# A change to a kernel

A Trainium2 kernel in raw Bass. Each change is traced through the code before it is run; then its result is given, and at the end why.

## The inputs

From the reference program:

~~~python
kernel_name = 'mk_xattn_ffn_d1_seqx_r4_8e1ab7'
~~~

The reference program's inputs, by name, type and shape:

~~~text
x: float32 [64, 256, 256]
ctx_1024: float32 [64, 120, 256]
L0_xattn_Wq: float32 [256, 256]
L0_xattn_bq: float32 [256]
L0_xattn_Wk: float32 [256, 256]
L0_xattn_bk: float32 [256]
L0_xattn_Wv: float32 [256, 256]
L0_xattn_bv: float32 [256]
L0_xattn_ln_gamma: float32 [256]
L0_xattn_ln_beta: float32 [256]
L0_ffn_gate_w: float32 [16, 256]
L0_ffn_expert_w: float32 [16, 256, 256]
L0_ffn_expert_b: float32 [16, 256]
~~~

## The kernel

This version passes the check below. Parts that the changes do not touch are left out, as marked.

~~~python
from contextlib import ExitStack
import concourse.bass as bass
from concourse import mybir
F32 = mybir.dt.float32
F32R = mybir.dt.float32r
BF16 = mybir.dt.bfloat16
I32 = mybir.dt.int32
U32 = mybir.dt.uint32
ALU = mybir.AluOpType
ACT = mybir.ActivationFunctionType
AX_X = mybir.AxisListType.X
P = 128
NB, S, D = 64, 256, 256
SC = 120
NH = 16
E = 16
NT = S // P
KC = D // P
TOK = NB * S
SCALE = (D // NH) ** -0.5
EPS = 1e-5
W0_COL, W1_COL, S_COL, ID_COL, POS_COL, RANK_COL, E0_COL, E1_COL = range(D, D + 8)
ROW = D + 8
FULL = D + ROW
PAD = P
REGION = TOK + 2 * PAD
TILES = TOK // P + E
SPARE = E // 2 * REGION
ROWS = SPARE + E * P
PAD_ID = TOK
OUT_ROWS = TOK + 2 * E * P
DUMP = TILES * P
LEAD, FILLS, FACTS = 12, 48, 8
V = 16
PAIRS = V // 2
# ... lines 36 to 42 stand in the diff
class Batch:
    def __init__(self, c):
        self.c = c
    def __sub__(self, n):
        return Batch(self.c - n)
    def __add__(self, n):
        return Batch(self.c + n)
    def exists(self):
        return 0 <= self.c < NB
    def times(self, k, plus=0):
        return k * self.c + plus
# ... lines 54 to 57 left out
def settle(eng, passed):
    eng.sem_inc(passed, 1)
def dense_steps(step, low, high):
    for s in range(low, high):
        step(Batch(s))
def expert_bodies(eng, body, k, peel_first=0, peel_last=0):
    for i in range(peel_first):
        body(k, i)
    with eng.Fori(peel_first, TRIPS - peel_last) as i:
        body(k, i)
    for i in range(TRIPS - peel_last, TRIPS):
        body(k, i)
def pair_number(k, i, j):
    return i * PAIRS + (k * TRIPS * PAIRS + j)
def slot_uses(k, i, j, each, plus=0):
# ... lines 73 to 78 stand in the diff
        half = int(isinstance(i, int) and i * V >= P)
        row = (column * 2 + k) * 2 + half
        low = V - count if count > V // 2 else 0
        eng.load(regs[low:low + count], table[row:row + 1, bass.ds(i * V - half * P + low, count)])
        return [nc.snap(r, min_val=0, max_val=max_val) for r in regs[low:low + count]]
    return read
def build(nc, x, ctx_t, wkv_t, wq_t, gate_t, we_t, bkv, be, bq, gamma, beta, out):
    bins = [nc.dram_tensor("bins0", [ROWS, ROW], F32, kind="Internal").ap(),
            nc.dram_tensor("bins1", [DUMP + 2 * E * P, FULL], F32, kind="Internal").ap()]
    be_dram = nc.dram_tensor("be_dram", [3, E * D], BF16, kind="Internal").ap()
    def parts_as_rows(dram):
        return dram.rearrange("n (p m) -> p n m", p=P)
    with ExitStack() as ctx:
# ... lines 92 to 95 left out
        def sem(name):
            return ctx.enter_context(nc.semaphore(name))
        ident = sb("ident", [P, P])
        ones_row = sb("ones_row", [1, P])
        ones_bf = sb("ones_bf", [P, P], BF16)
        minus_ones = sb("minus_ones", [P, P])
        before = sb("before", [P, P], BF16)
        not_before = sb("not_before", [P, P], BF16)
        head_mask = sb("head_mask", [P, KC, P])
        iota_e = sb("iota_e", [P, E])
        id_step = sb("id_step", [P, NT], I32)
# ... lines 107 to 119 left out
        idle = sb("idle", [P, 2 * D], BF16)
# ... lines 121 to 158 left out
        cnt_i = sb("cnt_i", [P, 2, E], I32)
        tiles_i = sb("tiles_i", [P, 2, E], I32)
# ... lines 161 to 167 left out
        table = sb("table", [8, P], I32)
        base1 = sb("base1", [P, E])
        marks = sb("marks", [P, 2, 4, E])
        base_of = sb("base_of", [P, 4])
        row_in = sb("row_in", [P, V, FULL])
        row_flat = row_in[:].rearrange("p v r -> p (v r)")
        wkv = row_flat[:, 0:4 * D].rearrange("p (c n) -> p c n", c=KC)
        be_rows = row_flat[:, 4 * D:4 * D + E * D // 2].bitcast(BF16)
        put_at = sb("put_at", [P, V], I32)
        row_head = sb("row_head", [P, RB, 2, KC, P], F32R)
        row_rest = sb("row_rest", [P, RB, 2, KC, P], F32R)
        y = xh[:].rearrange("p a t d -> p (a t) d")[:, 0:V]
        ps_ht = ps("ps_ht", [P, KC, NT, P])
        ps_kv = ps("ps_kv", [P, 2 * D])
        ps_q = [ps(f"ps_q{n}", [P, 512]) for n in range(KC)]
        ps_mg = ps("ps_mg", [P, 512])
        ps_att = ps("ps_att", [P, NT, D])
        ps_h2t = ps("ps_h2t", [P, KC, NT, P])
        ps_rank = ps("ps_rank", [P, 512])
        ktv = ps_mg[:, 0:D]
        logits = ps_mg[:, D:D + NT * E].rearrange("p (t e) -> p t e", e=E)
        rank = ps_rank[:, 0:NT * 2 * E].rearrange("p (t c e) -> p t c e", t=NT, e=E)
        ps_rt = [ps_ht, ps_h2t] + [b[:].rearrange("p (t c n) -> p t c n", t=2, c=KC) for b in (ps_mg, ps_rank)]
        ps_y = [ps_att] + [b[:].rearrange("p (t d) -> p t d", t=2) for b in (ps_q[1], ps_kv, ps_q[0])]
        YB = len(ps_y)
        ps_fold = ps_ht[:].rearrange("p c t n -> p (c t n)")
        s_w = [sem(f"weights{n}_loaded") for n in range(4)]
        s_we = [sem(f"expert_weights_loaded{n}") for n in range(WE_PIECES)]
        s_whead = sem("weight_heads_ready")
        s_wrest = sem("weight_rests_ready")
        s_whalf = sem("weight_halves_added")
        s_wsum = sem("weight_column_sums_ready")
        s_fold = sem("weights_with_bias_ready")
        s_gsum = sem("gate_column_sums_ready")
        s_gfold = sem("gate_weights_centred")
        s_be_in = sem("expert_bias_loaded")
        s_const = sem("pool_constants_made")
        s_step = sem("pool_step_done")
        s_passed = sem("passed_by_pool")
# ... lines 207 to 210 left out
        s_init = sem("dram_fill_written")
# ... lines 212 to 219 left out
        s_row = [sem(f"rows_scattered{n}") for n in range(4)]
# ... lines 221 to 255 left out
        s_pick = sem("rank_picked")
        s_pos = sem("positions_ready")
        s_end = sem("rank_ends_ready")
        s_tab = sem("table_step")
        s_found = sem("table_columns_ready")
        s_tt = sem("table_transposed")
        s_table = sem("table_placed")
        s_in = [sem(f"row_pair_loaded{n}") for n in range(PAIRS)]
        s_prt = sem("row_pair_transposed")
        s_rhead = sem("row_heads_ready")
# ... lines 266 to 271 stand in the diff
        s_put = [sem(f"pair_rows_put{n}") for n in range(PAIRS)]
        x_v = x.rearrange("(n p t) d -> n p t d", p=P, t=NT)
        def batch_of(view, b):
            return view[b.c]
        def pieces(step, each):
            return range(max(0, min(step * each, WE_PIECES)), max(0, min((step + 1) * each, WE_PIECES)))
        def piece(n):
            return slice(n * E * D // WE_PIECES, (n + 1) * E * D // WE_PIECES)
        block = ctx.enter_context(nc.Block())
        @block.sync
        def _(sp):
            def load(b):
                n = b.buf(4)
                if b.c >= 4:
                    sp.wait_ge(s_xb, (b - 4).times(1, 1))
                    sp.wait_ge(s_h, (b - 4).times(1, 1))
                    sp.wait_ge(s_crest, (b - 4).times(1, 1))
                sp.dma_start(x_sb[:, n], batch_of(x_v, b)).then_inc(s_x[n], 16)
                sp.dma_start(c_sb[:, n], batch_of(ctx_t, b)).then_inc(s_c[n], 16)
            load(Batch(0))
            sp.dma_start(kv_bias[:], bkv.partition_broadcast(SC)).then_inc(s_w[1], 16)
            sp.dma_start(be_in[:], be.rearrange("(p n) -> p n", p=P)).then_inc(s_be_in, 16)
            sp.dma_start(wkv, wkv_t.rearrange("(c p) n -> p c n", p=P)).then_inc(s_w[0], 16)
            sp.dma_start(wq[:], wq_t.rearrange("(c p) n -> p c n", p=P)).then_inc(s_w[2], 16)
            sp.dma_start(bq_sb[:], bq).then_inc(s_w[2], 16)
            sp.dma_start(beta_sb[:], beta.partition_broadcast(P)).then_inc(s_w[3], 16)
            sp.dma_start(gamma_sb[:], gamma.partition_broadcast(P)).then_inc(s_w[3], 16)
            sp.dma_start(wg[:], gate_t.rearrange("(c p) n -> p c n", p=P)).then_inc(s_w[3], 16)
            load(Batch(1))
            load(Batch(2))
            sp.wait_ge(s_split, 5)
            sp.dma_start(parts_as_rows(be_dram), be_part[:]).then_inc(s_ebd, 16)
            load(Batch(3))
            sp.wait_ge(s_zero, 3)
            sp.wait_ge(s_ebd, 16)
            sp.dma_start(be_rows[0:65:32, :], be_dram).then_inc(s_eb, 16)
            def prepare_experts(step):
                for n in pieces(step, 4):
                    sp.dma_start(we[:, :, piece(n)],
                                 we_t.rearrange("(c p) n -> p c n", p=P)[:, :, piece(n)]
                                 ).then_inc(s_we[n], 16)
                if step >= LEAD - 4:
                    sp.wait_ge(s_const, 2)
                    q = step - (LEAD - 4)
                    spare = bins[0][SPARE + 4 * q * P:SPARE + 4 * (q + 1) * P, :].rearrange("(j p) d -> p j d", p=P)
                    sp.dma_start(spare[:, :, 0:D], zeros[:, 0:D].unsqueeze(1).to_broadcast([P, 4, D])
                                 ).then_inc(s_init, 16)
                    sp.dma_start(spare[:, :, D:ROW], pad_facts[:, 1, 4 * q:4 * q + 4, :]).then_inc(s_init, 16)
                if step == LEAD - 5:
                    sp.wait_ge(s_const, 2)
                    regions = bins[0][0:SPARE, :].rearrange("(r n) d -> n r d", n=REGION)
                    facts = pad_facts[:, 0].rearrange("p (r o) d -> p r o d", o=2)
                    for o, ends in enumerate((regions[0:PAD], regions[REGION - PAD:REGION])):
                        sp.dma_start(ends[:, :, 0:D], zeros[:, 0:D].unsqueeze(1).to_broadcast([P, E // 2, D])
                                     ).then_inc(s_init, 16)
                        sp.dma_start(ends[:, :, D:ROW], facts[:, :, o, :]).then_inc(s_init, 16)
            facts_of_all = pad_facts[:].rearrange("p a e d -> p (a e) d")
            def fill_second(n):
                j = n % FACTS
                rows1 = bins[1][n * FILL * P:(n + 1) * FILL * P, :].rearrange("(n p) d -> p n d", p=P)
                sp.dma_start(rows1[:, :, 0:2 * D], zeros[:].unsqueeze(1).to_broadcast([P, FILL, 2 * D])
                             ).then_inc(s_prefill, 16)
                sp.dma_start(rows1[:, :, 2 * D:FULL], facts_of_all[:, j * FILL:(j + 1) * FILL, :]
# ... lines 335 to 338 left out
                    load(nxt)
                if s.c < LEAD:
                    prepare_experts(s.c)
                if LEAD <= s.c < LEAD + FILLS:
                    fill_second(s.c - LEAD)
            dense_steps(step, 0, NB)
            for n in range(4):
                sp.wait_ge(s_row[n], 32 * (NB // 4))
            sp.wait_ge(s_init, 2 * 16 * (E // 4 + 2))
            sp.wait_ge(s_table, 1)
# ... lines 349 to 377 stand in the diff
                        load_part(j, 0, FULL, s_in[j])
            expert_bodies(sp, load_first, 0, peel_first=1, peel_last=1)
            expert_bodies(sp, load_second, 1, peel_first=1)
            for j in range(PAIRS):
                sp.wait_ge(s_put[j], put_count(2, 0, j))
        @block.gpsimd
        def _(pool):
            steps = [0]
            def done(ins):
                steps[0] += 1
# ... lines 388 to 392 left out
            done(pool.memset(ones_bf[:], 1.0))
            done(pool.memset(ones_row[:], 1.0))
            done(pool.memset(minus_ones[:], -1.0))
            done(pool.affine_select(out=before[:], in_=ones_bf[:], compare_op=ALU.is_gt, fill=0.0, base=0,
                                    pattern=[[1, P]], channel_multiplier=-1))
            done(pool.affine_select(out=not_before[:], in_=ones_bf[:], compare_op=ALU.is_ge, fill=0.0, base=0,
# ... lines 399 to 406 left out
            done(pool.iota(iota_e[:], [[1, E]], base=0, channel_multiplier=0,
# ... lines 408 to 417 left out
            done(pool.tensor_scalar(base_less[:], bin_base[:, 0], float(1 - P), None, ALU.add))
# ... lines 419 to 421 left out
            ids = rows[:].bitcast(I32)[:, :, :, ID_COL]
            pool.iota(ids, [[S, 4], [1, NT]], base=0, channel_multiplier=NT).then_inc(s_const, 1)
            pool.wait_ge(s_w[3], 48)
            def make_pads():
# ... lines 426 to 428 left out
                done(pool.memset(pad_facts[:, :, :, E1_COL - D], -1.0))
                number = pad_facts[:].bitcast(I32)
                done(pool.iota(number[:, :, :, RANK_COL - D], [[E * P, 2], [P, E]], base=DUMP, channel_multiplier=1))
                pool.iota(number[:, :, :, ID_COL - D], [[E * P, 2], [P, E]], base=PAD_ID,
                          channel_multiplier=1).then_inc(s_const, 1)
            def context_rest(b):
# ... lines 435 to 437 left out
                pool.tensor_tensor(c_rest[:, b.buf(2)], c_sb[:, b.buf(4)],
                                   c_head[:, b.buf(2)].bitcast(F32),
                                   ALU.subtract).then_inc(s_crest, 1)
            context_rest(Batch(0))
            def step(s):
# ... lines 443 to 447 left out
                if s.exists():
                    n = s.buf(2)
                    pool.wait_ge(s_x[s.buf(4)], s.uses(4, 16))
                    pool.tensor_tensor(x_beta[:, n], x_sb[:, s.buf(4)],
                                       beta_sb[:].unsqueeze(1).to_broadcast([P, NT, D]),
                                       ALU.add).then_inc(s_xb, 1)
                if s.c == 0:
                    make_pads()
                if s.c >= 1:
                    for n in pieces(s.c - 1, 1):
# ... lines 458 to 460 left out
                        pool.tensor_tensor(we_sum[:, n % 2], we[:, 0, piece(n)], we[:, 1, piece(n)],
                                           ALU.add).then_inc(s_whalf, 1)
                if s.c >= 4:
                    for n in pieces(s.c - 4, 1):
                        pool.wait_ge(s_whead, n + 1)
                        pool.tensor_tensor(we_rest[:, :, piece(n)], we[:, :, piece(n)],
                                           we_head[:, :, piece(n)].bitcast(F32),
                                           ALU.subtract).then_inc(s_wrest, 1)
                f = s - 3
                if f.exists():
                    r = rows[:, f.buf(4)]
                    if f.c >= 4:
                        pool.wait_ge(s_row[f.buf(4)], (f - 4).uses(4, 32))
                        ids = r[:, :, ID_COL].bitcast(I32)
                        pool.tensor_tensor(ids, ids, id_step[:], ALU.add).then_inc(s_id, 1)
                    pool.wait_ge(s_topi, f.times(1, 1))
                    pool.tensor_copy(r[:, :, E1_COL], top_i[:, f.buf(2), :, 1]).then_inc(s_e1, 1)
                    if f.c < NB - 1:
# ... lines 479 to 482 left out
                    pool.wait_ge(s_w1, f.times(1, 1))
                    pool.wait_ge(s_e1, f.times(1, 1))
                    pool.wait_ge(s_pos, f.times(1, 1))
                    for t in range(NT):
                        pool.indirect_dma_start(
                            out=bins[0], in_=r[:, t, :],
                            out_offset=bass.IndirectOffsetOnAxis(
                                ap=r[:, t, POS_COL:POS_COL + 1].bitcast(I32), axis=0),
                            in_offset=None).then_inc(s_row[f.buf(4)], 16)
            dense_steps(step, 0, NB + 3)
# ... lines 493 to 508 stand in the diff
            pe.matmul(ps_rank[:, 0:NT * 2 * E], ones_row[:], bin_base[0:1].rearrange("o t c e -> o (t c e)"),
                      start=True, stop=False, skip_group_check=True).then_inc(s_rank0, 1)
            def project_kv(s):
                pe.wait_ge(s_crest, s.times(1, 1))
                if s.c >= 1:
                    pe.wait_ge(s_kv, (s - 1).times(1, 1))
                elif s.c == 0:
                    pe.wait_ge(s_wkvr, 1)
                for c in range(KC):
                    head, rest = c_head[:, s.buf(2), c, :], c_rest[:, s.buf(2), c, :]
                    pe.matmul(ps_kv[0:SC, :], head, wkv_head[:, c, :], start=(c == 0), stop=False)
                    pe.matmul(ps_kv[0:SC, :], head, wkv_rest[:, c, :], start=False, stop=False)
                    mm = pe.matmul(ps_kv[0:SC, :], rest, wkv_head[:, c, :], start=False, stop=(c == KC - 1))
                mm.then_inc(s_pkv, 1)
            def attend(b):
# ... lines 524 to 527 left out
                for t in range(NT):
                    for c in range(KC):
                        mm = pe.matmul(ps_att[:, t, c * P:(c + 1) * P], q_t[:, c, t, :], kvm[:, c, :],
                                       start=True, stop=True)
                mm.then_inc(s_patt, 1)
            def transpose_h(b):
# ... lines 534 to 540 left out
                for c in range(KC):
                    for t in range(NT):
                        mm = pe.transpose(ps_ht[:, c, t, :], h[:, b.buf(4), t, c * P:(c + 1) * P], ident[:])
                mm.then_inc(s_pht, 1)
            def multiply_ktv(b):
# ... lines 546 to 548 left out
                for c in range(KC):
                    mm = pe.matmul(ktv[:, c * P:(c + 1) * P], kv[:, 0, c * P:(c + 1) * P],
                                   kv[:, 1, c * P:(c + 1) * P], start=True, stop=True)
                mm.then_inc(s_pm, 1)
            def project_q(b, dc):
# ... lines 554 to 559 left out
                for c in range(KC):
                    mm = pe.matmul(ps_q[dc][:, 0:S], wq[:, c, dc * P:(dc + 1) * P], h_t[:, c, :, :],
                                   start=(c == 0), stop=(c == KC - 1))
                mm.then_inc(s_pq, 1)
            def transpose_h2(b):
# ... lines 565 to 567 left out
                for c in range(KC):
                    for t in range(NT):
                        mm = pe.transpose(ps_h2t[:, c, t, :], rows[:, b.buf(4), t, c * P:(c + 1) * P], ident[:])
                mm.then_inc(s_ph2t, 1)
            def gate(b):
                pe.wait_ge(s_h2t, b.times(1, 1))
                pe.wait_ge(s_m, (b + 2).times(1, 1) if (b + 2).exists() else NB)
                if b.c >= NB - 2:
                    pe.wait_ge(s_sc, b.c)
                elif b.c == 0:
                    pe.wait_ge(s_gfold, 1)
                for t in range(NT):
                    for c in range(KC):
                        mm = pe.matmul(logits[:, t, :], h2_t[:, c, t, :], wg_centred[:, c, :],
                                       start=(c == 0), stop=(c == KC - 1))
                mm.then_inc(s_pg, 1)
# ... lines 584 to 586 left out
            def close_ranks(b):
                pe.wait_ge(s_pick, b.times(1, 1))
                counted(0, not_before, b, 0)
                counted(0, ones_bf, b, 1)
                return counted(1, not_before, b, 1)
            def rank_tokens(b):
# ... lines 593 to 596 left out
                counted(1, ones_bf, b, 0)
                counted(1, before, b, 1).then_inc(s_prk, 1)
            def sum_gate_columns(b):
                pe.wait_ge(s_w[3], 48)
                pe.wait_ge(s_ht, b.times(1, 1))
                for c in range(KC):
                    mm = pe.matmul(ps_fold[:, 0:E], minus_ones[:], wg[:, c, :], start=(c == 0), stop=(c == KC - 1))
                mm.then_inc(s_gsum, 1)
            def sum_columns(n, b):
                pe.wait_ge(s_whalf, n + 1)
                pe.wait_ge(s_ht, b.times(1, 1))
                if n == 0:
# ... lines 609 to 614 stand in the diff
                if s.exists():
# ... lines 616 to 625 stand in the diff
                if s.c == 1:
                    sum_gate_columns(s)
                if s.c >= 2:
                    for n in pieces(s.c - 2, 1):
                        sum_columns(n, s)
                if (s - 2).exists():
# ... lines 632 to 658 stand in the diff
                        w_head = we_head[:, c, bass.ds(at[2 * j + t], D)]
                        pe.matmul(o, heads, w_head, start=(c == 0), stop=False)
# ... lines 661 to 666 stand in the diff
                for j in range(PAIRS):
                    starting = isinstance(i, int) and i == 0 and j < 2
                    ending = isinstance(i, int) and i == TRIPS - 1 and j >= PAIRS - 2
                    if not starting and not ending:
                        transpose_rows(k, i, j + 2)
                    products(k, i, j, at)
                    if starting:
                        transpose_rows(k, i, j + 2)
            pe.wait_ge(s_wrest, WE_PIECES)
            for k in range(2):
                if k == 1:
                    keep_warm(ps_rank, WARM_BOUNDARY)
# ... lines 679 to 681 left out
                expert_bodies(pe, multiply, k, peel_first=1, peel_last=1)
        @block.scalar
        def _(act):
# ... lines 685 to 687 left out
            def context_head(b):
# ... lines 689 to 691 left out
                act.activation(c_head[:, b.buf(2)], c_sb[:, b.buf(4)], ACT.Copy).then_inc(s_chead, 1)
            context_head(Batch(0))
            act.wait_ge(s_w[0], 16)
            act.activation(wkv_head[:], wkv, ACT.Copy).then_inc(s_wkvh, 1)
            def inverse_root(n, b):
                act.wait_ge(s_mv[n], b.times(1, 1))
                act.activation(lnv[:, n, :], st[:, n, b.buf(2), :, 2], ACT.Ln, bias=eps[:, 0:1],
                               scale=1.0 / D).then_inc(s_ln[n], 1)
                act.wait_ge(s_ln[n], b.times(1, 1))
                if n == 2:
                    act.activation(sigma[:], lnv[:, n, :], ACT.Exp, scale=0.5)
                act.activation(rstd[:, n, b.buf(2), :], lnv[:, n, :], ACT.Exp, scale=-0.5).then_inc(s_rstd[n], 1)
            def copy_q(b, dc):
# ... lines 705 to 709 left out
                act.activation(q_t[:, dc, :, :].rearrange("p t n -> p (t n)"), ps_q[dc][:, 0:S], ACT.Identity,
# ... lines 711 to 716 left out
            def shift_of_x1(b):
                act.wait_ge(s_rstd[2], b.times(1, 1))
                if b.c >= 4:
                    act.wait_ge(s_row[b.buf(4)], (b - 4).uses(4, 32))
                for t in range(NT):
                    a = act.activation(rows[:, b.buf(4), t, S_COL:S_COL + 1], st[:, 2, b.buf(2), t, 1:2], ACT.Identity,
                                       bias=sigma[:, t:t + 1], scale=-1.0)
# ... lines 724 to 730 left out
            def normalise_x(b):
# ... lines 732 to 735 left out
                for t in range(NT):
                    a = act.activation(h[:, b.buf(4), t, :], x_sb[:, b.buf(4), t, :], ACT.Identity,
                                       bias=nmr[:, t:t + 1], scale=rstd[:, 0, b.buf(2), t:t + 1])
                a.then_inc(s_h, 1)
            def copy_h_t(b):
# ... lines 741 to 743 left out
                act.activation(h_t[:], ps_ht[:], ACT.Copy).then_inc(s_ht, 1)
            def copy_h2_t(b):
# ... lines 746 to 748 left out
                act.activation(h2_t[:], ps_h2t[:], ACT.Copy).then_inc(s_h2t, 1)
            def step(s):
# ... lines 751 to 764 left out
                if b.exists():
                    copy_h2_t(b)
                if s.exists():
                    copy_q(s, 0)
                    copy_q(s, 1)
                if nxt.exists():
                    normalise_x(nxt)
                if (s + 2).exists():
                    context_head(s + 2)
                for n in pieces(s.c - 3, 1):
# ... lines 775 to 797 stand in the diff
                    starting = isinstance(i, int) and i == 0 and j < 4
                    if starting and j >= 2:
                        weigh(k, i, j - 2)
                    head_rows(k, i, j)
# ... lines 802 to 807 stand in the diff
        @block.vector
        def _(dve):
            dve.memset(eps[:], EPS).then_inc(s_zero, 1)
            dve.memset(idle[:].bitcast(U32), 0).then_inc(s_zero, 1)
            dve.memset(be_rows.bitcast(U32), 0).then_inc(s_zero, 1)
            def split(src, rest, part, n):
                dve.tensor_copy(part[:, 0, :], src).then_inc(s_split, 1)
                dve.wait_ge(s_split, n + 1)
                dve.tensor_tensor(rest[:, 0, :], src, part[:, 0, :], ALU.subtract).then_inc(s_split, 1)
                dve.wait_ge(s_split, n + 2)
                dve.tensor_copy(part[:, 1, :], rest[:, 0, :]).then_inc(s_split, 1)
                dve.wait_ge(s_split, n + 3)
                dve.tensor_tensor(rest[:, 1, :], rest[:, 0, :], part[:, 1, :], ALU.subtract).then_inc(s_split, 1)
# ... lines 821 to 829 left out
            def copy_scores(b):
# ... lines 831 to 833 left out
                dve.tensor_tensor(scores, logits, rstd[:, 2, b.buf(2), :].unsqueeze(2).to_broadcast([P, NT, E]),
# ... lines 835 to 839 left out
            def score_gaps(b):
                dve.wait_ge(s_top, b.times(1, 1))
                dve.tensor_tensor(gaps[:], scores_top[:, :, 0:E + 2], top[:, :, 0:1].to_broadcast([P, NT, E + 2]),
                                  ALU.subtract).then_inc(s_gap, 1)
# ... lines 844 to 849 left out
            def mark_experts(b):
                dve.wait_ge(s_topi, b.times(1, 1))
                dve.tensor_tensor(onehot[:, b.buf(2)], iota_e[:].unsqueeze(1).unsqueeze(1).to_broadcast([P, NT, 2, E]),
                                  top_i[:, b.buf(2), :, 0:2].unsqueeze(3).to_broadcast([P, NT, 2, E]),
                                  ALU.is_equal).then_inc(s_oh, 1)
            def sum_exps(b):
                dve.wait_ge(s_exp, b.times(1, 1))
                dve.tensor_reduce(sums[:], exps[:, :, 0:E], AX_X, ALU.add).then_inc(s_sums, 1)
# ... lines 858 to 873 left out
            def place(b):
                dve.wait_ge(s_pick, b.times(1, 1))
                if b.c >= 4:
                    dve.wait_ge(s_row[b.buf(4)], (b - 4).uses(4, 32))
                with nc.allow_low_precision(reason="one whole number of each sum is not zero"):
                    dve.tensor_reduce(rows[:, b.buf(4), :, POS_COL:RANK_COL + 1].bitcast(I32),
                                      picked[:].rearrange("p (t c) e -> p t c e", t=NT), AX_X, ALU.add,
                                      apply_absolute_value=True).then_inc(s_pos, 1)
            def add_attention(b):
                dve.wait_ge(s_patt, b.times(1, 1))
                dve.wait_ge(s_h, b.times(1, 1))
                dve.tensor_tensor(att[:], ps_att[:], h[:, b.buf(4)], ALU.add).then_inc(s_att, 1)
            def add_kv_bias(b):
# ... lines 887 to 889 left out
                dve.tensor_tensor(kv[:].rearrange("p a d -> p (a d)"), ps_kv[0:SC, :], kv_bias[:],
                                  ALU.add).then_inc(s_kv, 1)
# ... lines 892 to 897 left out
            def scale(b):
                dve.wait_ge(s_mv[1], b.times(1, 1))
                for t in range(NT):
                    i = dve.scalar_tensor_tensor(out=scaled[:, t, :], in0=att[:, t, :],
                                                 scalar=st[:, 1, b.buf(2), t, 1:2], in1=gamma_sb[:],
                                                 op0=ALU.subtract, op1=ALU.mult)
                i.then_inc(s_scaled, 1)
            def finish_x1(b):
# ... lines 906 to 910 left out
                for t in range(NT):
                    dve.scalar_tensor_tensor(out=x1[:, b.buf(2), t, :], in0=scaled[:, t, :],
                                             scalar=rstd[:, 1, b.buf(2), t:t + 1],
                                             in1=x_beta[:, b.buf(2), t, :], op0=ALU.mult,
                                             op1=ALU.add).then_inc(s_x1, 1)
            def centre_gate():
                dve.wait_ge(s_gsum, 1)
                dve.scalar_tensor_tensor(out=wg_centred[:], in0=ps_fold[:, 0:E].unsqueeze(1).to_broadcast([P, KC, E]),
                                         scalar=1.0 / D, in1=wg[:], op0=ALU.mult, op1=ALU.add).then_inc(s_gfold, 1)
            def fold_bias(n):
                dve.wait_ge(s_wsum, n + 1)
                part = we[:, :, piece(n)]
                dve.scalar_tensor_tensor(out=part, in0=ps_fold.unsqueeze(1).to_broadcast([P, KC, 2 * D]),
                                         scalar=1.0 / D, in1=part, op0=ALU.mult, op1=ALU.add).then_inc(s_fold, 1)
            def step(s):
                p, b, f, nxt = s - 1, s - 2, s - 3, s + 1
                if s.c == 0:
                    dve.wait_ge(s_wkvh, 1)
                    dve.tensor_tensor(wkv_rest[:], wkv, wkv_head[:].bitcast(F32), ALU.subtract).then_inc(s_wkvr, 1)
# ... lines 930 to 967 left out
                if p.exists():
                    scale(p)
# ... lines 970 to 977 left out
                if f.c == NB - 1:
# ... lines 979 to 983 left out
            dense_steps(step, -1, NB + 3)
# ... lines 985 to 992 left out
            done(dve.tensor_tensor(cnt_i[:], totals, base_less[:], ALU.subtract))
# ... lines 994 to 998 left out
            dve.tensor_scalar(sh[:, :, :, 1], ends[:, :, :, 1], -1.0, 1.0, ALU.mult, ALU.add)
            for k in range(2):
                dve.scalar_tensor_tensor(out=sh[:, k, :, 0], in0=tp[:, k, :, 0], scalar=-float(P),
                                         in1=ends[:, k, :, 0], op0=ALU.mult, op1=ALU.add)
            a, d = 0, 1
            while d < E:
                done(dve.tensor_tensor(runs[:, 1 - a], runs[:, a], scan[:, a, :, E // 2 - d:E // 2 + E - d], ALU.add))
                a, d = 1 - a, 2 * d
            upto, before_e = runs[:, a], runs[:, 1 - a]
            done(dve.tensor_scalar(shift[:, :, E], upto[:, :, E - 1], -float(P), float(SPARE), ALU.mult, ALU.add),
                 dve.tensor_tensor(before_e, upto, tiles_f[:], ALU.subtract))
            done(dve.scalar_tensor_tensor(out=shift[:, :, 0:E], in0=before_e, scalar=-float(P),
                                          in1=shift[:, :, 0:E], op0=ALU.mult, op1=ALU.add),
                 dve.tensor_tensor(reached[:], tile_no[:].unsqueeze(1).unsqueeze(3).to_broadcast([P, 2, 2, E]),
                                   upto.unsqueeze(2).to_broadcast([P, 2, 2, E]), ALU.is_ge))
            done(dve.tensor_tensor(delta[:], shift[:, :, 1:E + 1], shift[:, :, 0:E], ALU.subtract),
                 dve.tensor_reduce(found[:, 1], reached[:], AX_X, ALU.add))
            done(dve.tensor_tensor(reached_d[:], reached[:],
                                   delta[:].unsqueeze(2).to_broadcast([P, 2, 2, E]), ALU.mult))
            done(dve.tensor_reduce(found[:, 0], reached_d[:], AX_X, ALU.add))
            done(dve.tensor_tensor(found[:, 0], found[:, 0],
                                   shift[:, :, 0:1].to_broadcast([P, 2, 2]), ALU.add))
            dve.scalar_tensor_tensor(out=found[:, 0], in0=tile_no[:].unsqueeze(1).to_broadcast([P, 2, 2]),
                                     scalar=float(P), in1=found[:, 0], op0=ALU.mult, op1=ALU.add)
            dve.tensor_scalar(found[:, 1], found[:, 1], float(E - 1), float(D), ALU.min,
                              ALU.mult).then_inc(s_found, 1)
            done(dve.tensor_scalar(base1[:], before_e[:, 1], float(P), None, ALU.mult))
# ... lines 1026 to 1059 stand in the diff
                at.then_inc(s_sum2, 1)
            def choice(k, i):
                for j in range(PAIRS):
                    starting = isinstance(i, int) and i == 0 and j < 4
# ... lines 1064 to 1071 stand in the diff
                expert_bodies(dve, choice, k, peel_first=1)
                for j in range(PAIRS - 2, PAIRS):
                    sum_rows(k, TRIPS - 1, j)
def kernel(**inputs):
    import numpy as np
    import concourse.bacc as bacc
    from concourse.bass_utils import run_bass_kernel_spmd
    g = {n.replace("L0_xattn_", "").replace("L0_ffn_", ""): np.asarray(v) for n, v in inputs.items()}
    c = np.ascontiguousarray
    arrays = {
        "x": c(g["x"].reshape(TOK, D)),
        "ctx_t": c(g["ctx_1024"].transpose(0, 2, 1).reshape(NB, KC, P, SC).transpose(0, 2, 1, 3)),
# ... lines 1084 to 1099 left out
    return r.results[0]["out_rows"][0:TOK].reshape(NB, S, D)
~~~

## The check

Each version is built for the chip and then run in the instruction-level simulator with its race detector on. The run must end, and the outputs must be finite and agree with the reference within bounds. A version can fail by a data race, a semaphore race, a deadlock, NaN or inf, wrong values, a read of memory that it has not written, or a refusal by the build. The simulator fills memory that was never written with NaN and refuses most reads of bytes that still belong to an earlier tile. The race detector takes semaphore waits and drains, with what follows from them, as order. Queue order serves between TensorE's matmuls and transposes, except in the row-tile case below; on another engine it does not order a compute instruction's write after an earlier compute instruction's read, whatever the distance. It also counts as data races, when nothing orders them, two engines on one PSUM bank and 32-partition quadrant, reads included; two matmuls from different row tiles of one tiling mode into one bank and quadrant; and two Pool instructions in which different Q7 cores both read or both write the same 16 partitions, the cores being counted from each operand's start partition. A wait on an engine's compute instruction covers its earlier compute instructions. Most reads of SBUF or PSUM bytes last written under another tensor's name are refused, padding included.

## Change 1, to the kernel above

~~~diff
--- before.py
+++ after.py
@@ -36,7 +36,8 @@
 FILL = TILES // FILLS
 TRIPS = TILES // V
 FULL_TILES = TOK // P + E - 1
-WARM_TABLE, WARM_LOADS, WARM_BOUNDARY = 16, 20, 36
+WARM_DRAIN = {NB: (6, 3), NB + 1: (5, 3), NB + 2: (6, 0)}
+WARM_TABLE, WARM_LOADS, WARM_BOUNDARY = 15, 18, 56
 WE_PIECES = 8
 RB = 4
 LOG_EXP_SET = 6
@@ -73,6 +74,10 @@
     return i * each + each * (k * TRIPS + j // PAIRS + plus)
 def put_count(k, i, j):
     return slot_uses(k, i, j, 32) - k * 16 * (TILES - FULL_TILES) * (j % PAIRS == PAIRS - 1)
+def loads_done(k, i, j):
+    return slot_uses(k, i, j, 32, 1) - 16 * (k + 1) * (j % PAIRS == 0)
+def is_first(i, j):
+    return isinstance(i, int) and i == 0 and j == 0
 def table_reader(nc, eng, table, column, max_val):
     regs = [eng.alloc_register(f"column{column}_{n}") for n in range(V)]
     def read(k, i, count=V):
@@ -266,6 +271,13 @@
         s_rt = sem("row_pair_copied")
         s_py = sem("pair_multiplied")
         s_y = sem("pair_result_ready")
+        s_in1 = sem("first_tile_loaded")
+        s_prt1 = sem("first_tile_transposed")
+        s_rhead1 = sem("first_tile_heads_ready")
+        s_rt1 = sem("first_tile_copied")
+        s_py1 = sem("first_tile_multiplied")
+        s_y1 = sem("first_tile_result_ready")
+        s_sum1 = sem("first_tile_summed")
         s_loc = sem("second_position_step")
         s_part = [sem(f"partial_sums_loaded{n}") for n in range(PAIRS)]
         s_sum2 = sem("pair_rows_summed")
@@ -349,29 +361,30 @@
             first_rows = table_reader(nc, sp, table, 0, ROWS - P)
             def load_first(k, i):
                 first_trip = isinstance(i, int) and i == 0
-                firsts = first_rows(k, i, V // 4 if first_trip else V)
+                firsts = first_rows(k, i, 2 if first_trip else V)
                 for j in range(PAIRS):
                     if not first_trip:
                         sp.wait_ge(s_put[j], put_count(k, i, j))
-                    elif 2 * j == V // 4:
-                        firsts += first_rows(k, i, V - V // 4)
+                    elif j == 1:
+                        firsts += first_rows(k, i, V - 2)
+                        continue
                     for t in range(2):
-                        sp.dma_start(row_in[:, 2 * j + t, D:FULL],
-                                     bins[k][bass.ds(firsts[2 * j + t], P), :]).then_inc(s_in[j], 16)
+                        sp.dma_start(row_in[:, 2 * j + t, D:FULL], bins[k][bass.ds(firsts[2 * j + t], P), :]
+                                     ).then_inc(s_in1 if is_first(i, 2 * j + t) else s_in[j], 16)
             def load_second(k, i):
                 def load_part(j, low, high, landed):
                     for t in range(2 * j, 2 * j + 2):
-                        sp.dma_start(row_in[:, t, low:high],
-                                     bins[k][bass.ds(i * (V * P) + t * P, P), low:high]).then_inc(landed, 16)
+                        sp.dma_start(row_in[:, t, low:high], bins[k][bass.ds(i * (V * P) + t * P, P), low:high]
+                                     ).then_inc(s_in1 if low == D and is_first(i, t) else landed, 16)
                 if isinstance(i, int) and i == 0:
                     for j in range(PAIRS):
                         sp.wait_ge(s_put[j], put_count(1, 0, j))
-                    for half in range(2):
-                        pairs = range(half * PAIRS // 2, (half + 1) * PAIRS // 2)
-                        for j in pairs:
-                            load_part(j, D, FULL, s_in[j])
-                        for j in pairs:
-                            load_part(j, 0, D, s_part[j])
+                    load_part(0, D, FULL, s_in[0])
+                    load_part(0, 0, D, s_part[0])
+                    for j in range(2, PAIRS):
+                        load_part(j, D, FULL, s_in[j])
+                        load_part(j - 1, 0, D, s_part[j - 1])
+                    load_part(PAIRS - 1, 0, D, s_part[PAIRS - 1])
                 else:
                     for j in range(PAIRS):
                         sp.wait_ge(s_sum2, pair_number(k, i, j) - PAIRS + 1)
@@ -493,16 +506,19 @@
             pool.wait_ge(s_prefill, 2 * 16 * FILLS)
             def put(k, i):
                 for j in range(PAIRS):
-                    pool.wait_ge(s_sum2, pair_number(k, i, j) + 1)
-                    settle(pool, s_passed)
                     last = isinstance(i, int) and i == TRIPS - 1
                     for t in range(2 * j, min(2 * j + 2, FULL_TILES - i * V) if last else 2 * j + 2):
+                        if is_first(i, t):
+                            pool.wait_ge(s_sum1, k + 1)
+                        elif t == 2 * j or is_first(i, j):
+                            pool.wait_ge(s_sum2, pair_number(k, i, j) + 1)
+                            settle(pool, s_passed)
                         pool.indirect_dma_start(
                             out=bins[1] if k == 0 else out, in_=row_in[:, t, :] if k == 0 else y[:, t, :],
                             out_offset=bass.IndirectOffsetOnAxis(ap=put_at[:, t:t + 1], axis=0),
                             in_offset=None).then_inc(s_put[j], 16)
-            expert_bodies(pool, put, 0, peel_last=1)
-            expert_bodies(pool, put, 1, peel_last=1)
+            for k in range(2):
+                expert_bodies(pool, put, k, peel_first=1, peel_last=1)
         @block.tensor
         def _(pe):
             pe.wait_ge(s_const, 1)
@@ -609,6 +625,9 @@
                     pe.wait_ge(s_eb, 16)
                 pe.matmul(ps_fold, ones_bf[:], be_rows[:, piece(n)], start=True, stop=False)
                 pe.matmul(ps_fold, minus_ones[:], we_sum[:, n % 2], start=False, stop=True).then_inc(s_wsum, 1)
+            def keep_warm(bank, times):
+                for _ in range(times):
+                    pe.matmul(bank[:, 0:2 * D], ones_bf[:], idle[:], start=True, stop=True)
             def step(s):
                 if (s - 1).exists():
                     attend(s - 1)
@@ -616,10 +635,13 @@
                     transpose_h(s)
                     project_kv(s)
                     project_q(s, 0)
+                warm = WARM_DRAIN.get(s.c, (0, 0))
+                keep_warm(ps_q[0], warm[0])
                 if (s - 3).exists():
                     rank_tokens(s - 3)
                 if (s - 2).exists():
                     transpose_h2(s - 2)
+                keep_warm(ps_q[0], warm[1])
                 if s.exists():
                     multiply_ktv(s)
                     project_q(s, 1)
@@ -632,27 +654,36 @@
                     gate(s - 2)
             dense_steps(step, 0, NB + 3)
             close_ranks(Batch(NB - 1)).then_inc(s_end, 1)
-            def keep_warm(bank, times):
-                for _ in range(times):
-                    pe.matmul(bank[:, 0:2 * D], ones_bf[:], idle[:], start=True, stop=True)
             keep_warm(ps_q[0], WARM_TABLE)
             pe.wait_ge(s_found, 1)
             pe.transpose(ps_kv[0:8, 0:P], found[:].rearrange("p q c h -> p (q c h)"), ident[:]).then_inc(s_tt, 1)
             keep_warm(ps_q[0], WARM_LOADS)
             def transpose_rows(k, i, j):
-                pe.wait_ge(s_in[j % PAIRS], slot_uses(k, i, j, 32, 1))
+                if is_first(i, j):
+                    pe.wait_ge(s_in1, 16 * (k + 1))
+                else:
+                    pe.wait_ge(s_in[j % PAIRS], loads_done(k, i, j))
                 for t in range(2):
+                    if is_first(i, j) and t == 1:
+                        pe.wait_ge(s_in[0], loads_done(k, i, j))
                     for c in range(KC):
                         at = D + c * P
                         mm = pe.transpose(ps_rt[j % RB][:, t, c, :],
                                           row_in[:, 2 * (j % PAIRS) + t, at:at + P], ident[:])
+                    if is_first(i, j) and t == 0:
+                        mm.then_inc(s_prt1, 1)
                 mm.then_inc(s_prt, 1)
             pe.wait_ge(s_table, 1)
             offsets = table_reader(nc, pe, table, 1, (E - 1) * D)
             def products(k, i, j, at):
                 number = pair_number(k, i, j)
-                pe.wait_ge(s_rt, number + 1)
+                if is_first(i, j):
+                    pe.wait_ge(s_rt1, k + 1)
+                else:
+                    pe.wait_ge(s_rt, number + 1)
                 for t in range(2):
+                    if is_first(i, j) and t == 1:
+                        pe.wait_ge(s_rt, number + 1)
                     o = ps_y[j % YB][:, t, :]
                     for c in range(KC):
                         heads, rests = row_head[:, j % RB, t, c, :], row_rest[:, j % RB, t, c, :]
@@ -661,6 +692,8 @@
                         pe.matmul(o, rests, w_head, start=False, stop=False)
                         mm = pe.matmul(o, heads, we_rest[:, c, bass.ds(at[2 * j + t], D)], start=False,
                                        stop=(c == KC - 1))
+                    if is_first(i, j) and t == 0:
+                        mm.then_inc(s_py1, 1)
                 mm.then_inc(s_py, 1)
             def multiply(k, i):
                 at = first_at if isinstance(i, int) and i == 0 else offsets(k, i)
@@ -775,23 +808,49 @@
                     act.wait_ge(s_fold, n + 1)
                     act.activation(we_head[:, :, piece(n)], we[:, :, piece(n)], ACT.Copy).then_inc(s_whead, 1)
             dense_steps(step, -1, NB + 3)
+            firsts = table_reader(nc, act, table, 0, ROWS - P)
+            def load_second_pair(k):
+                if k == 0:
+                    for n in range(4):
+                        act.wait_ge(s_row[n], 32 * (NB // 4))
+                    act.wait_ge(s_init, 2 * 16 * (E // 4 + 2))
+                    act.wait_ge(s_table, 1)
+                    first = firsts(0, 0, 4)
+                else:
+                    for j in range(PAIRS):
+                        act.wait_ge(s_put[j], put_count(1, 0, j))
+                for t in (2, 3):
+                    rows_in = bins[0][bass.ds(first[t], P), :] if k == 0 else bins[1][t * P:(t + 1) * P, D:FULL]
+                    act.dma_start(row_in[:, t, D:FULL], rows_in).then_inc(s_in[1], 16)
             def head_rows(k, i, j):
                 number = pair_number(k, i, j)
+                if is_first(i, j):
+                    act.wait_ge(s_prt1, k + 1)
+                    if k == 1:
+                        act.wait_ge(s_py, number + 1 - RB)
+                    act.activation(row_head[:, 0, 0], ps_rt[0][:, 0], ACT.Copy).then_inc(s_rhead1, 1)
+                    act.wait_ge(s_prt, number + 1)
+                    act.activation(row_head[:, 0, 1], ps_rt[0][:, 1], ACT.Copy).then_inc(s_rhead, 1)
+                    return
                 act.wait_ge(s_prt, number + 1)
                 if not (isinstance(number, int) and number < RB):
                     act.wait_ge(s_py, number + 1 - RB)
                 act.activation(row_head[:, j % RB], ps_rt[j % RB][:], ACT.Copy).then_inc(s_rhead, 1)
             def weigh(k, i, j):
                 number = pair_number(k, i, j)
-                act.wait_ge(s_py, number + 1)
+                act.wait_ge(s_py1 if is_first(i, j) else s_py, k + 1 if is_first(i, j) else number + 1)
                 if k == 1 and not (isinstance(number, int) and number < (TRIPS + 1) * PAIRS):
                     act.wait_ge(s_put[j % PAIRS], put_count(k, i, j))
-                bank = j % YB
+                bank, first = j % YB, is_first(i, j)
                 j = j % PAIRS
                 for t in range(2):
+                    if first and t == 1:
+                        act.wait_ge(s_py, number + 1)
                     to = y[:, 2 * j + t, :] if k == 1 else row_in[:, 2 * j + t, 0:D]
                     w = D + (W0_COL, W1_COL)[k]
                     a = act.activation(to, ps_y[bank][:, t, :], ACT.Relu, scale=row_in[:, 2 * j + t, w:w + 1])
+                    if first and t == 0:
+                        a.then_inc(s_y1, 1)
                 a.then_inc(s_y, 1)
             def choice(k, i):
                 for j in range(PAIRS):
@@ -802,6 +861,7 @@
                     if not starting:
                         weigh(k, i, j - 2)
             for k in range(2):
+                load_second_pair(k)
                 expert_bodies(act, choice, k, peel_first=2)
                 for j in range(PAIRS - 2, PAIRS):
                     weigh(k, TRIPS - 1, j)
@@ -1026,34 +1086,57 @@
             dve.wait_ge(s_tt, 1)
             dve.tensor_copy(table[:], ps_kv[0:8, 0:P]).then_inc(s_table, 1)
             def rest_rows(k, i, j):
-                dve.wait_ge(s_rhead, pair_number(k, i, j) + 1)
+                number = pair_number(k, i, j)
+                if is_first(i, j):
+                    dve.wait_ge(s_rhead1, k + 1)
+                    dve.tensor_tensor(row_rest[:, 0, 0], ps_rt[0][:, 0], row_head[:, 0, 0].bitcast(F32),
+                                      ALU.subtract).then_inc(s_rt1, 1)
+                    dve.wait_ge(s_rhead, number + 1)
+                    dve.tensor_tensor(row_rest[:, 0, 1], ps_rt[0][:, 1], row_head[:, 0, 1].bitcast(F32),
+                                      ALU.subtract).then_inc(s_rt, 1)
+                    return
+                dve.wait_ge(s_rhead, number + 1)
                 dve.tensor_tensor(row_rest[:, j % RB], ps_rt[j % RB][:], row_head[:, j % RB].bitcast(F32),
                                   ALU.subtract).then_inc(s_rt, 1)
-            def locate(i, j):
-                tiles = slice(2 * j, 2 * j + 4)
-                at = i * (3 * PAIRS // 2) + 3 * j // 2
+            def locate(i, j, pairs):
+                n = 2 * pairs
+                tiles = slice(2 * j, 2 * j + n)
+                at = 3 * j if pairs == 1 else i * (3 * PAIRS // 2) + 3 * j // 2 + 3
                 facts = row_in[:, tiles, D:FULL]
-                dve.tensor_tensor(marks[:, 0], iota_e[:].unsqueeze(1).to_broadcast([P, 4, E]),
-                                  facts[:, :, E1_COL:E1_COL + 1].to_broadcast([P, 4, E]), ALU.is_equal).then_inc(s_loc, 1)
+                dve.tensor_tensor(marks[:, 0, 0:n], iota_e[:].unsqueeze(1).to_broadcast([P, n, E]),
+                                  facts[:, :, E1_COL:E1_COL + 1].to_broadcast([P, n, E]), ALU.is_equal).then_inc(s_loc, 1)
                 dve.wait_ge(s_loc, at + 1)
-                dve.tensor_tensor(marks[:, 1], marks[:, 0], base1[:].unsqueeze(1).to_broadcast([P, 4, E]),
+                dve.tensor_tensor(marks[:, 1, 0:n], marks[:, 0, 0:n], base1[:].unsqueeze(1).to_broadcast([P, n, E]),
                                   ALU.mult).then_inc(s_loc, 1)
                 dve.wait_ge(s_loc, at + 2)
-                dve.tensor_reduce(base_of[:], marks[:, 1], AX_X, ALU.add).then_inc(s_loc, 1)
+                dve.tensor_reduce(base_of[:, 0:n], marks[:, 1, 0:n], AX_X, ALU.add).then_inc(s_loc, 1)
                 dve.wait_ge(s_loc, at + 3)
-                dve.tensor_tensor(put_at[:, tiles], base_of[:], facts[:, :, RANK_COL].bitcast(I32), ALU.add)
+                dve.tensor_tensor(put_at[:, tiles], base_of[:, 0:n], facts[:, :, RANK_COL].bitcast(I32), ALU.add)
             def sum_rows(k, i, j):
                 number = pair_number(k, i, j)
-                dve.wait_ge(s_y, number + 1)
+                first = is_first(i, j)
+                dve.wait_ge(s_y1 if first else s_y, k + 1 if first else number + 1)
                 if k == 1:
                     dve.wait_ge(s_part[j % PAIRS], 32)
                 j = j % PAIRS
                 pair = slice(2 * j, 2 * j + 2)
                 if k == 0:
                     for t in range(2 * j, 2 * j + 2):
+                        if first and t == 1:
+                            dve.wait_ge(s_y, number + 1)
                         at = dve.scalar_tensor_tensor(out=row_in[:, t, 0:D], in0=row_in[:, t, D:2 * D],
                                                       scalar=row_in[:, t, D + S_COL:D + S_COL + 1],
                                                       in1=row_in[:, t, 0:D], op0=ALU.subtract, op1=ALU.add)
+                        if first and t == 0:
+                            at.then_inc(s_sum1, 1)
+                elif first:
+                    for t in range(2):
+                        if t == 1:
+                            dve.wait_ge(s_y, number + 1)
+                        dve.tensor_copy(put_at[:, t:t + 1], row_in[:, t, D + ID_COL:D + ID_COL + 1].bitcast(I32))
+                        at = dve.tensor_tensor(y[:, t, :], y[:, t, :], row_in[:, t, 0:D], ALU.add)
+                        if t == 0:
+                            at.then_inc(s_sum1, 1)
                 else:
                     dve.tensor_copy(put_at[:, pair], row_in[:, pair, D + ID_COL].bitcast(I32))
                     at = dve.tensor_tensor(y[:, pair], y[:, pair], row_in[:, pair, 0:D], ALU.add)
@@ -1064,8 +1147,10 @@
                     if starting and j >= 2:
                         sum_rows(k, i, j - 2)
                     rest_rows(k, i, j)
-                    if k == 0 and j % 2 == 1:
-                        locate(i, j - 1)
+                    if k == 0 and starting and j < 2:
+                        locate(i, j, 1)
+                    elif k == 0 and j % 2 == 1:
+                        locate(i, j - 1, 2)
                     if not starting:
                         sum_rows(k, i, j - 2)
             for k in range(2):
~~~

### Trace

**Step 1. The hunks in order.**
1. Constants: new `WARM_DRAIN`, changed warm counts.
2. `loads_done` and `is_first`: helpers for the `s_in` targets and for telling the first pair or tile.
3. Seven new semaphores, `s_in1` to `s_sum1`.
4. SP: table reads of 2 then 14; pair 1 of the first trip is skipped; tile 0 signals `s_in1`; the `s_part` loads are reordered.
5. Pool `put`: tile 0 waits on `s_sum1`; the first trip is peeled.
6. PE: `keep_warm` moves up.
7. PE `step`: warm matmuls into `ps_q[0]` at steps 64 to 66.
8. PE `transpose_rows` and `products`: pair 0 is split by tile (`ps_rt[0]`, `ps_y[0]`, `s_prt1`, `s_rt1`).
9. PE: `s_py1` after tile 0.
10. ACT: `load_second_pair` (`row_in[:, 2:4]`, `s_in[1]`); `head_rows` and `weigh` are split by tile.
11. ACT: the call of `load_second_pair`.
12. DVE: `rest_rows` and `sum_rows` are split by tile; `locate` takes a pair count (`s_loc`, `marks`, `base_of`, `put_at`).
13. DVE: the calls of `locate`.

**Step 2. Load counts.** TILES = 144, TRIPS = 9, PAIRS = 8, FULL = 520, FULL_TILES = 143. Do the `s_in` targets match the loads?
- For k=0, i=0, tile 0 raises `s_in1` to 16 and tile 1 raises `s_in[0]` to 16. `loads_done(0,0,0)` = 32 − 16 = 16.
- `loads_done(0,0,8)` = 64 − 16 = 48, which is 16 + 32 after trip 1.
- The end of k=0 leaves `s_in[0]` at 9·32 − 16 = 272. Tile 1 of k=1 makes it 288, and `loads_done(1,0,0)` = 320 − 32 = 288.
- The last target, `loads_done(1,8,0)` = 576 − 32 = 544, equals 288 + 8·32.
- `s_in[1]` gets its 32 of each first trip from ACT, so its targets are unchanged.
- In later trips of k=1 `low` is 0, so `s_in1` stops at 32, the value that PE waits on.
- `s_part[0]`, `s_part[1..6]` (as `j - 1`) and `s_part[7]` each receive 32.

Every target is met exactly.

**Step 3. Table reads.** `count=2` gives `low` = 0 and registers 0 and 1. `count=14` exceeds 8, so `low` = 2 and registers 2 to 15 are loaded. `firsts` holds 16 entries in tile order. ACT's `count=4` gives entries 0 to 3 and uses 2 and 3, after `act.wait_ge(s_table, 1)`. The indices fit.

**Step 4. ACT's DMAs.** The ACT queue may issue a plain fp32 copy. For k=0 the destination is columns 1296:1560 and 1816:2080 of `row_flat`, inside `be_rows` (1024:3072). Is PE's last read of `be_rows` over?
- `sum_columns` precedes the matmul that increments `s_tt`, DVE waits on `s_tt` and then increments `s_table`, and ACT waits on that.
- The source `bins[0]` is covered by the `s_row` and `s_init` waits.
- For k=1 ACT waits on `s_put[j]` ≥ 288 (272 for j=7). These puts need `s_sum2`, which needs `s_y`, and ACT has issued the last `weigh(0, 8, j)` before `load_second_pair(1)`.

No cycle arises, and both accesses are ordered.

**Step 5. Warm matmuls.** At step 64 `keep_warm(ps_q[0], 6)` writes the bank that `copy_q(63, 0)` reads on ACT. It stands after `attend(63)`, which consumes `q_t`. The waits of `attend` are left out, so this step gives no finding. `idle` is set before the third `s_zero` increment, which SP waits on before the DMA that raises `s_eb`; PE waits on `s_eb` in `sum_columns`.

**Step 6. PSUM layout.** `ps_ht` is [128, 2, 2, 128]; as the output of fp32 transposes that is 2048 bytes per partition. `ps_att` is [128, 2, 256], also 2048 bytes. Eight such tensors (`ps_ht`, `ps_kv`, two `ps_q`, `ps_mg`, `ps_att`, `ps_h2t`, `ps_rank`) fill the 16 KiB. So `ps_rt[0]` = `ps_ht` is one bank, with tile 0 in bytes 0:1024 and tile 1 in bytes 1024:2048, on all four quadrants. `ps_y[0]` = `ps_att` divides the same way.

**Step 7. The split transposes, k=0, i=0, j=0.**
- PE waits on `s_in1` ≥ 16, transposes into `ps_rt[0][:, 0]`, and runs `mm.then_inc(s_prt1, 1)`.
- PE then waits only `pe.wait_ge(s_in[0], loads_done(k, i, j))` and transposes into `ps_rt[0][:, 1]`.
- ACT waits `act.wait_ge(s_prt1, k + 1)` and reads `ps_rt[0][:, 0]` into `row_head[:, 0, 0]`.

Does anything order ACT's read of tile 0 against PE's writes of tile 1? ACT's wait covers PE up to the second transpose of tile 0. `act.wait_ge(s_prt, number + 1)` comes after the read. PE's wait on `s_in[0]` follows from an SP DMA that depends on `s_table` alone, and `transpose_rows` holds no wait on `s_rhead1` or `s_rt1`. The whole function is printed, so no hidden line sits between the two tiles.

The Trainium skill, in "PSUM — Partial Sum Buffer", states that two engines on one bank and quadrant collide even at disjoint columns, and that the guard has to go by bank rather than by address. The check counts the same pairing. A PE write and an ACT read meet in `ps_ht` with no order in either direction: a data race, independent of the schedule.

**Step 8. The same bank, DVE.** `dve.wait_ge(s_rhead1, k + 1)` lets DVE read `ps_rt[0][:, 0]` after ACT's first copy only. That read is unordered against PE's tile 1 transposes. It is also unordered against ACT's read of `ps_rt[0][:, 1]`, which waits on `s_prt` and not on `s_rt1`. Reads against reads count, so two more conflicts follow.

**Step 9. The split products.** PE increments `s_py1` after the six matmuls of tile 0, waits on `s_rt` ≥ 1, and writes `ps_y[0][:, 1]`. ACT's `weigh(0,0,0)` reads `ps_y[0][:, 0]` after `s_py1` ≥ 1. Its earlier wait `s_prt` ≥ 2 in `head_rows(0,0,1)` refers to the transposes of pair 1, which `multiply` does not issue after `products(0,0,0)`; their call is left out. On the printed lines, `ps_att` has a further unordered PE write and ACT read.

**Step 10. `s_loc`.** In trip 0 the calls start at 0 (j=0) and 3 (j=1), then `locate(0,2,2)` at 6, `locate(0,4,2)` at 9 and `locate(0,6,2)` at 12, ending at 15. Trip 1 starts at 12 + 0 + 3 = 15, and trip 8 starts at 99 and ends at 111 = 15 + 8·12. The rewrite of `base_of` follows the wait on `at + 2`, which covers the previous call's last read. `locate(0,0,1)` reads the facts of tiles 0 and 1 after `s_rhead` ≥ 1, hence after both loads. The counts agree.

**Step 11. Pool puts.** Tile 0 waits on `s_sum1` ≥ k+1. That increment is on a DVE instruction later than the write of `put_at[:, 0]`, in `locate` for k=0 and in the `tensor_copy` for k=1, so the wait covers it. Tile 1 takes the `is_first(i, j)` branch and waits on `s_sum2` ≥ 1 (73 for k=1). `s_put` still gains 32 per pair, with tile 143 omitted in the last trip. Each new semaphore reaches 2 (`s_in1` 32), once per k, and the paired increments sit on different instructions.

**Step 12. Weighing.** The counts close, no printed operand is illegal, and no wait cycle appears. The first fault that the printed lines establish is step 7: ACT's copy of tile 0 and PE's transposes of tile 1 share the bank of `ps_ht` with no semaphore between them, at the first pair of k=0, on every schedule. Steps 8 and 9 come after it and are of the same kind. The forecast is a PSUM bank conflict reported as a data race.

Verdict before the run: it fails with a data race (chance of passing: 5 in 100).

### Result

The version failed with a data race.

~~~text
PsumBankConflict: PSUM bank conflict (core 0): PE WRITE(ps_ht) and the earlier Activation READ(ps_ht) both use PSUM bank 0, partitions 0-31, and nothing orders them: the earlier instruction is Activation instruction #1228 and engine PE is only synchronized with Activation instructions through #1225.
Prior Instruction I-11785 : ACT Activation wait:S[first_tile_transposed]>=1 out=[dt.float32r@row_head_set:[[2048, 128], [1, 256]]] in=[dt.float32@ps_ht_set:[[512, 128], [1, 256]], 0, 1, 0] func=ActivationFunctionType.Copy  update:S[first_tile_heads_ready]++1
Current Instruction I-6556 :  PE Matmult wait:S[row_pair_loaded0]>=16 out=[dt.float32@ps_ht_set+256:[[512, 128], [1, 128]]] in=[dt.float32@ident_set:[[128, 128], [1, 128]], dt.float32@row_in_set+776:[[8320, 128], [1, 128]]] start_tensor_calc=True stop_tensor_calc=True is_transpose=True tile_size=(128, 128) tile_position=(0, 0) 
~~~

## Trying a fix

Step 7 found this: Activation's read after `first_tile_transposed` >= 1 and PE's write at `ps_ht_set+256` after `row_pair_loaded0` >= 16 are its tile 0 copy and tile 1 transposes, in bank 0. Separate banks for tile 1 also mend steps 8 and 9.

~~~diff
--- before.py
+++ after.py
@@ -669,5 +669,5 @@
                     for c in range(KC):
                         at = D + c * P
-                        mm = pe.transpose(ps_rt[j % RB][:, t, c, :],
+                        mm = pe.transpose(ps_rt[RB - 1 if is_first(i, j) and t == 1 else j % RB][:, t, c, :],
                                           row_in[:, 2 * (j % PAIRS) + t, at:at + P], ident[:])
                     if is_first(i, j) and t == 0:
@@ -685,5 +685,5 @@
                     if is_first(i, j) and t == 1:
                         pe.wait_ge(s_rt, number + 1)
-                    o = ps_y[j % YB][:, t, :]
+                    o = ps_y[YB - 1 if is_first(i, j) and t == 1 else j % YB][:, t, :]
                     for c in range(KC):
                         heads, rests = row_head[:, j % RB, t, c, :], row_rest[:, j % RB, t, c, :]
@@ -831,5 +831,5 @@
                     act.activation(row_head[:, 0, 0], ps_rt[0][:, 0], ACT.Copy).then_inc(s_rhead1, 1)
                     act.wait_ge(s_prt, number + 1)
-                    act.activation(row_head[:, 0, 1], ps_rt[0][:, 1], ACT.Copy).then_inc(s_rhead, 1)
+                    act.activation(row_head[:, 0, 1], ps_rt[RB - 1][:, 1], ACT.Copy).then_inc(s_rhead, 1)
                     return
                 act.wait_ge(s_prt, number + 1)
@@ -846,4 +846,5 @@
                 for t in range(2):
                     if first and t == 1:
+                        bank = YB - 1
                         act.wait_ge(s_py, number + 1)
                     to = y[:, 2 * j + t, :] if k == 1 else row_in[:, 2 * j + t, 0:D]
@@ -1093,5 +1094,5 @@
                                       ALU.subtract).then_inc(s_rt1, 1)
                     dve.wait_ge(s_rhead, number + 1)
-                    dve.tensor_tensor(row_rest[:, 0, 1], ps_rt[0][:, 1], row_head[:, 0, 1].bitcast(F32),
+                    dve.tensor_tensor(row_rest[:, 0, 1], ps_rt[RB - 1][:, 1], row_head[:, 0, 1].bitcast(F32),
                                       ALU.subtract).then_inc(s_rt, 1)
                     return
~~~

Tile 1 now uses `ps_rank` and `ps_q[0]`, so neither half meets the other's bank. Pair 3 reuses them only after `s_rt` has covered the tile 1 reads: its transposes follow `products` of pair 1, and its products follow `weigh` of pair 0. No PSUM, wait or count is added. The risk is an earlier reader of `ps_rank` in left-out lines, likely covered by `s_found`, or a second fault that the first hid. Chance of passing: 80 in 100.

The patched version passed the check.

The run confirms that no reported conflict remains with tile 1 of pair 0 in `ps_rank` and `ps_q[0]`; the patched version was not run on a chip. The patch cures the fault and gives up no overlap of the change. The forecast's `s_found` cover was a guess at left-out lines. No run tested the `ps_y` hunks alone. PE waits on `s_rt1` and `s_y1` before tile 1 were another place to mend, with less overlap; that was not run, and the wait on `s_y1` is free of a deadlock only if the left-out call issues pair 1's transposes before `products` of pair 0.

## Why change 1 failed

The rule is that two engines on one bank and quadrant need a semaphore between them, even at disjoint columns. The check and the Trainium skill, "PSUM — Partial Sum Buffer", agree on it. In the kernel before the change ACT waited on `s_prt`, raised only after both tiles.

A chip would be harmed whenever the two accesses overlap: that page reports status 1004 and mostly wrong data for colliding reads (not run for this kernel).

The trace in hindsight. Step 7 decided it, on step 6's layout, and named the reported pair. Step 7 has one false phrase, "depends on `s_table` alone": SP also waits on `s_row[n]` ≥ 512 and `s_init` ≥ 192, neither of which follows ACT's copy, so the finding stands. Step 6 took fp32 for `ps_ht` although the helper that makes it is left out; the message confirms the dtype. Step 9 rested on the left-out call of pair 1's transposes; the conflicts of steps 8 and 9 are likely but were not reported, since the check stopped earlier. Step 5's doubt rested on left-out waits; the patched version keeps those warm matmuls and passes, which settles it for the simulator only.

To carry over. When a change splits a pair into per-tile stages so that a reader starts early, add up the bytes of the PSUM tensor. If both tiles share one 2 KiB bank, check that the early read and every access of the other tile by another engine, reads included, are ordered, or that the two sit in different banks or different 32-partition quadrants.
